# A change to a kernel

A Trainium2 kernel in Tile. Each change is traced through the code before it is run; then its result is given, and at the end why.

## The inputs

From the reference program:

~~~python
kernel_name = 'mk_sandwich_d1_jaxref_r4_4ece8e'
~~~

The reference program's inputs, by name, type and shape:

~~~text
L0_attn_x: float32 [16, 512, 256]
L0_attn_in_proj_w: float32 [1288, 256]
L0_attn_conv_w: float32 [768, 4]
L0_attn_conv_b: float32 [768]
L0_attn_dt_bias: float32 [8]
L0_attn_A_log: float32 [8]
L0_attn_D: float32 [8]
L0_attn_norm_w: float32 [512]
L0_attn_out_proj_w: float32 [256, 512]
L0_ffn_W1: float32 [1024, 256]
L0_ffn_b1: float32 [1024]
L0_ffn_W2: float32 [256, 1024]
L0_ffn_b2: float32 [256]
~~~

## The kernel

This version passes the check below.

~~~python
from contextlib import ExitStack
import concourse.bass as bass
import concourse.tile as tile
from concourse import mybir
from concourse.masks import make_identity
from concourse._compat import with_exitstack
F32 = mybir.dt.float32
AF = mybir.ActivationFunctionType
ALU = mybir.AluOpType
AX = mybir.AxisListType
PSUM = bass.MemoryType.PSUM
P = 128
L = 512
NC = L // P
DM = 256
DI = 512
NST = 128
NH = 8
HD = 64
CONV = DI + 2 * NST
NCV = CONV // P
DPROJ = 2 * DI + 2 * NST + NH
FF = 1024
NF = FF // P
EPS = 1e-5
ATANH = [1.0 / k for k in (17, 15, 13, 11, 9, 7, 5, 3)]
@with_exitstack
def mamba_ffn_kernel(
    ctx: ExitStack,
    tc: tile.TileContext,
    x: bass.AP,
    w_in: bass.AP,
    conv_w: bass.AP,
    conv_b: bass.AP,
    dt_bias: bass.AP,
    a_log: bass.AP,
    d_skip: bass.AP,
    norm_w: bass.AP,
    w_out: bass.AP,
    w1: bass.AP,
    b1: bass.AP,
    w2: bass.AP,
    b2: bass.AP,
    out: bass.AP,
):
    nc = tc.nc
    NB = x.shape[0]
    const = ctx.enter_context(tc.tile_pool(name="const", bufs=1))
    io = ctx.enter_context(tc.tile_pool(name="io", bufs=4))
    sa = ctx.enter_context(tc.tile_pool(name="sa", bufs=2))
    three = ctx.enter_context(tc.tile_pool(name="three", bufs=3))
    one = ctx.enter_context(tc.tile_pool(name="one", bufs=1))
    big = ctx.enter_context(tc.tile_pool(name="big", bufs=4))
    sb = ctx.enter_context(tc.tile_pool(name="sb", bufs=2))
    small = ctx.enter_context(tc.tile_pool(name="small", bufs=3))
    ps_a = ctx.enter_context(tc.tile_pool(name="ps_a", bufs=2, space=PSUM))
    ps_tr = ctx.enter_context(tc.tile_pool(name="ps_tr", bufs=2, space=PSUM))
    ps_y = ctx.enter_context(tc.tile_pool(name="ps_y", bufs=2, space=PSUM))
    ps_c = ctx.enter_context(tc.tile_pool(name="ps_c", bufs=2, space=PSUM))
    xin = {}
    def load_x(b):
        xt = io.tile([P, NC, DM], F32, tag="xin", name=f"xin_{b}")
        nc.sync.dma_start(xt, x[b].rearrange("(c p) d -> p c d", p=P))
        xin[b] = xt
    load_x(0)
    ident = const.tile([P, P], F32)
    make_identity(nc, ident)
    ones = const.tile([P, P], F32)
    nc.gpsimd.memset(ones, 1.0)
    incl = const.tile([P, P], F32)
    nc.gpsimd.affine_select(
        out=incl, in_=ones, compare_op=ALU.is_ge, fill=0.0, base=0,
        pattern=[[1, P]], channel_multiplier=-1,
    )
    after = const.tile([P, P], F32)
    nc.gpsimd.affine_select(
        out=after, in_=ones, compare_op=ALU.is_gt, fill=0.0, base=0,
        pattern=[[-1, P]], channel_multiplier=1,
    )
    mhalf = const.tile([P, NC], F32)
    nc.gpsimd.memset(mhalf, -0.5)
    win_sb = const.tile([P, 2, DPROJ], F32)
    win_v = w_in.rearrange("(k p) n -> p k n", p=P)
    nc.sync.dma_start(win_sb[:, :, DI : DI + CONV], win_v[:, :, DI : DI + CONV])
    cw_sb = const.tile([P, NCV, 4], F32)
    nc.scalar.dma_start(cw_sb, conv_w)
    cb_sb = const.tile([P, NCV], F32)
    nc.scalar.dma_start(cb_sb, conv_b)
    nc.sync.dma_start(win_sb[:, :, 0:DI], win_v[:, :, 0:DI])
    nc.sync.dma_start(win_sb[:, :, DI + CONV :], win_v[:, :, DI + CONV :])
    dtb = const.tile([P, NH], F32)
    nc.scalar.dma_start(dtb, dt_bias.partition_broadcast(P))
    alog = const.tile([P, NH], F32)
    nc.scalar.dma_start(alog, a_log.partition_broadcast(P))
    dsk = const.tile([P, NH], F32)
    nc.scalar.dma_start(dsk, d_skip.partition_broadcast(P))
    nw_sb = const.tile([P, DI // P], F32)
    nc.scalar.dma_start(nw_sb, norm_w)
    b1_sb = const.tile([P, NF], F32)
    nc.scalar.dma_start(b1_sb, b1)
    b2_sb = const.tile([P, DM], F32)
    nc.scalar.dma_start(b2_sb, b2.partition_broadcast(P))
    wo_sb = const.tile([P, DI // P, DM], F32)
    nc.sync.dma_start(wo_sb, w_out.rearrange("(k p) n -> p k n", p=P))
    w1_sb = const.tile([P, 2, FF], F32)
    nc.sync.dma_start(w1_sb, w1.rearrange("(k p) n -> p k n", p=P))
    w2_sb = const.tile([P, NF, DM], F32)
    nc.sync.dma_start(w2_sb, w2.rearrange("(k p) n -> p k n", p=P))
    negA = const.tile([P, NH], F32)
    nc.scalar.activation(negA, alog, AF.Exp)
    nc.vector.tensor_scalar_mul(negA, negA, -1.0)
    def fold_norm():
        for k in range(DI // P):
            nc.vector.tensor_scalar_mul(wo_sb[:, k, :], wo_sb[:, k, :], nw_sb[:, k : k + 1])
    def ternary(w, n):
        part = small.tile([P, 1], F32, tag="tpart", name=f"tpart_{n}")
        nc.vector.tensor_reduce(part, w, AX.XY, ALU.add, apply_absolute_value=True)
        tot = ps_tr.tile([P, 512], F32, tag="tr", name=f"ttot_{n}")
        nc.tensor.matmul(tot[:, 0:1], ones, part, start=True, stop=True)
        half = small.tile([P, 1], F32, tag="thalf", name=f"thalf_{n}")
        nc.vector.tensor_scalar(half, tot[:, 0:1], 1.0 / (DM * FF), 1e-8, ALU.mult, ALU.max)
        nc.vector.tensor_scalar_mul(half, half, 0.5)
        nhalf = small.tile([P, 1], F32, tag="tnhalf", name=f"tnhalf_{n}")
        nc.vector.tensor_scalar_mul(nhalf, half, -1.0)
        flat = w.rearrange("p k n -> p (k n)")
        for q in range(2):
            wq = flat[:, q * 1024 : (q + 1) * 1024]
            low = one.tile([P, 1024], F32, tag="r", name=f"tlow_{n}_{q}")
            nc.vector.tensor_scalar(low, wq, nhalf, None, ALU.is_lt)
            nc.vector.scalar_tensor_tensor(low, wq, half, low, ALU.is_gt, ALU.subtract)
            nc.vector.tensor_sub(low, low, wq)
            nc.vector.tensor_add(wq, wq, low)
    def row_stats(src, name):
        st = small.tile([P, NC, 6], F32, tag="st", name=f"st_{name}")
        mv = small.tile([P, NC, 2], F32, tag="mv", name=f"mv_{name}")
        for c in range(NC):
            nc.vector.bn_stats(st[:, c, :], src[:, c, :])
            nc.vector.bn_aggr(mv[:, c, :], st[:, c, :])
        rs = small.tile([P, NC], F32, tag="rs", name=f"rs_{name}")
        nc.vector.tensor_scalar_add(rs, mv[:, :, 1], EPS)
        nc.gpsimd.tensor_tensor(rs, rs, mhalf, ALU.pow)
        return mv, rs
    def normalized(dst, src, name):
        mv, rs = row_stats(src, name)
        for c in range(NC):
            nc.vector.tensor_scalar(
                dst[:, c, :], src[:, c, :], mv[:, c, 0:1], rs[:, c : c + 1],
                ALU.subtract, ALU.mult,
            )
    def transposed(dst, src, name):
        for k in range(2):
            pt = ps_tr.tile([P, 512], F32, tag="tr", name=f"pt_{name}_{k}")
            for c in range(NC):
                nc.tensor.transpose(
                    pt[:, c * P : (c + 1) * P], src[:, c, k * P : (k + 1) * P], ident
                )
            nc.scalar.copy(dst[:, k, :], pt)
    def heads(t):
        return t.rearrange("p (h d) -> p h d", h=NH)
    def stage_a(b):
        if b + 1 < NB:
            load_x(b + 1)
        x1 = three.tile([P, NC, DM], F32, tag="x1", name=f"x1_{b}")
        normalized(x1, xin[b], f"a{b}")
        x1T = one.tile([P, 2, L], F32, tag="x1T", name=f"x1T_{b}")
        transposed(x1T, x1, f"a{b}")
        yield 0.9
        pdt = ps_tr.tile([P, 512], F32, tag="tr", name=f"pdt_{b}")
        for c in range(NC):
            for k in range(2):
                nc.tensor.matmul(
                    pdt[:, c * NH : (c + 1) * NH],
                    x1T[:, k, c * P : (c + 1) * P],
                    win_sb[:, k, DI + CONV :],
                    start=(k == 0), stop=(k == 1),
                )
        dt = sa.tile([P, NC, NH], F32, tag="dt", name=f"dt_{b}")
        nc.vector.tensor_tensor(
            dt, pdt[:, 0 : NC * NH].rearrange("p (c h) -> p c h", c=NC),
            dtb.unsqueeze(1).to_broadcast([P, NC, NH]), ALU.add,
        )
        yield 1.7
        xbc = sa.tile([P, NCV, L], F32, tag="xbc", name=f"xbc_{b}")
        zs = three.tile([P, NC, DI], F32, tag="zs", name=f"zs_{b}")
        seqs[b] = dict(x1=x1, dt=dt, xbc=xbc, zs=zs)
        for m in range(NCV):
            pm = ps_a.tile([P, L], F32, tag="a", name=f"pm_{b}_{m}")
            for k in range(2):
                nc.tensor.matmul(
                    pm, win_sb[:, k, DI + m * P : DI + (m + 1) * P], x1T[:, k, :],
                    start=(k == 0), stop=(k == 1),
                )
            cv = sb.tile([P, L], F32, tag="cv", name=f"cv_{b}_{m}", bufs=3)
            nc.scalar.activation(cv, pm, AF.Copy, scale=cw_sb[:, m, 3:4])
            for j in range(1, 4):
                nc.vector.scalar_tensor_tensor(
                    cv[:, j:], pm[:, 0 : L - j], cw_sb[:, m, 3 - j : 4 - j], cv[:, j:],
                    ALU.mult, ALU.add,
                )
            yield 1.7
            if m < NC:
                pz = ps_a.tile([P, L], F32, tag="a", name=f"pz_{b}_{m}")
                for k in range(2):
                    nc.tensor.matmul(
                        pz, x1T[:, k, m * P : (m + 1) * P], win_sb[:, k, 0:DI],
                        start=(k == 0), stop=(k == 1),
                    )
                nc.scalar.activation(zs[:, m, :], pz, AF.Silu)
            nc.scalar.activation(xbc[:, m, :], cv, AF.Silu, bias=cb_sb[:, m : m + 1])
            if m < NC:
                yield 1.7
    def stage_b1(b):
        dt = seqs[b]["dt"]
        e = small.tile([P, NC, NH], F32, tag="sp_e", name=f"sp_e_{b}")
        nc.vector.scalar_tensor_tensor(e, dt, -1.0, dt, ALU.mult, ALU.max)
        nc.scalar.activation(e, e, AF.Exp, scale=-1.0)
        z = small.tile([P, NC, NH], F32, tag="sp_z", name=f"sp_z_{b}")
        nc.vector.tensor_scalar_add(z, e, 2.0)
        nc.vector.reciprocal(z, z)
        nc.vector.tensor_mul(z, z, e)
        nc.vector.tensor_mul(e, z, z)
        acc = small.tile([P, NC, NH], F32, tag="sp_a", name=f"sp_a_{b}")
        nc.vector.tensor_scalar_mul(acc, e, ATANH[0])
        for k in ATANH[1:]:
            nc.vector.scalar_tensor_tensor(acc, acc, k, e, ALU.add, ALU.mult)
        nc.vector.scalar_tensor_tensor(acc, acc, 1.0, z, ALU.add, ALU.mult)
        nc.vector.tensor_scalar_max(dt, dt, 0.0)
        nc.vector.scalar_tensor_tensor(dt, acc, 2.0, dt, ALU.mult, ALU.add)
        a = small.tile([P, NC, NH], F32, tag="a", name=f"a_{b}")
        nc.vector.tensor_tensor(a, dt, negA.unsqueeze(1).to_broadcast([P, NC, NH]), ALU.mult)
        pd = ps_tr.tile([P, 512], F32, tag="tr", name=f"pd_{b}")
        W = NC * NH
        af = a.rearrange("p c h -> p (c h)")
        for i, tri in enumerate((incl, after, ones)):
            nc.tensor.matmul(pd[:, i * W : (i + 1) * W], tri, af, start=True, stop=True)
        dec = small.tile([P, 3, NC, NH], F32, tag="dec", name=f"dec_{b}")
        nc.scalar.activation(dec.rearrange("p i c h -> p (i c h)"), pd[:, 0 : 3 * W], AF.Exp)
        yield 0.5
        mts = []
        for c in range(NC):
            n = f"{b}_{c}"
            r = one.tile([P, NH, P], F32, tag="r", name=f"r_{n}")
            nc.gpsimd.tensor_tensor(
                r, incl.unsqueeze(1).to_broadcast([P, NH, P]),
                a[:, c, :].unsqueeze(2).to_broadcast([P, NH, P]), ALU.mult,
            )
            mt = big.tile([P, NH, P], F32, tag="mt", name=f"mt_{n}")
            for q in range(2):
                hs = slice(4 * q, 4 * q + 4)
                pe = ps_a.tile([P, 512], F32, tag="a", name=f"pe_{n}_{q}")
                nc.tensor.matmul(
                    pe, after, r[:, hs, :].rearrange("p h t -> p (h t)"), start=True, stop=True
                )
                nc.scalar.activation(mt[:, hs, :].rearrange("p h t -> p (h t)"), pe, AF.Exp)
                yield 0.85
            mts.append(mt)
        seqs[b].update(dec=dec, mts=mts)
    def stage_b2(b):
        s = seqs[b]
        dt, xbc, zs, dec, mts = s["dt"], s["xbc"], s["zs"], s["dec"], s["mts"]
        def over_d(t):
            return t.unsqueeze(2).to_broadcast([P, NH, HD])
        ss = small.tile([P, NC], F32, tag="ss", name=f"ss_{b}")
        def prepare(c):
            n = f"{b}_{c}"
            tok = slice(c * P, (c + 1) * P)
            px = ps_tr.tile([P, 512], F32, tag="tr", name=f"px_{n}")
            for m in range(4):
                nc.tensor.transpose(px[:, m * P : (m + 1) * P], xbc[:, m, tok], ident)
            xdt = sb.tile([P, DI], F32, tag="xdt", name=f"xdt_{n}")
            nc.vector.tensor_tensor(heads(xdt), heads(px), over_d(dt[:, c, :]), ALU.mult)
            xd = sb.tile([P, DI], F32, tag="xd", name=f"xd_{n}")
            nc.vector.tensor_tensor(heads(xd), heads(px), over_d(dsk), ALU.mult)
            pg = ps_tr.tile([P, 512], F32, tag="tr", name=f"pg_{n}")
            nc.tensor.matmul(pg[:, 0:P], xbc[:, 4, tok], xbc[:, 5, tok], start=True, stop=True)
            nc.tensor.transpose(pg[:, P : 2 * P], xbc[:, 4, tok], ident)
            cbt = sb.tile([P, P], F32, tag="cbt", name=f"cbt_{n}")
            nc.vector.tensor_tensor(cbt, pg[:, 0:P], incl, ALU.mult)
            bT = xend = None
            if c < NC - 1:
                bT = sb.tile([P, P], F32, tag="bT", name=f"bT_{n}")
                nc.vector.tensor_copy(bT, pg[:, P : 2 * P])
                xend = sb.tile([P, DI], F32, tag="xend", name=f"xend_{n}")
                nc.gpsimd.tensor_tensor(
                    heads(xend), heads(xdt), over_d(dec[:, 1, c, :]), ALU.mult
                )
            nc.vector.tensor_tensor(
                mts[c], mts[c], cbt.unsqueeze(1).to_broadcast([P, NH, P]), ALU.mult
            )
            return xdt, xd, bT, xend
        state = None
        ready = prepare(0)
        yield 0.8
        for c in range(NC):
            n = f"{b}_{c}"
            tok = slice(c * P, (c + 1) * P)
            xdt, xd, bT, xend = ready
            if c < NC - 1:
                pst = ps_y.tile([P, DI], F32, tag="y", name=f"pst_{n}")
                nc.tensor.matmul(pst, bT, xend, start=True, stop=True)
                nstate = sb.tile([P, DI], F32, tag="state", name=f"state_{n}")
                if c == 0:
                    nc.vector.tensor_copy(nstate, pst)
                else:
                    nc.gpsimd.tensor_tensor(
                        heads(nstate), heads(state), over_d(dec[:, 2, c, :]), ALU.mult
                    )
                    nc.vector.tensor_tensor(nstate, pst, nstate, ALU.add)
                yield 0.9
                ready = prepare(c + 1)
                yield 0.8
            py = ps_y.tile([P, DI], F32, tag="y", name=f"py_{n}")
            for h in range(NH):
                nc.tensor.matmul(
                    py[:, h * HD : (h + 1) * HD], mts[c][:, h, :], xdt[:, h * HD : (h + 1) * HD],
                    start=True, stop=True,
                )
            y = sb.tile([P, DI], F32, tag="yt", name=f"y_{n}")
            nc.vector.tensor_tensor(y, py, xd, ALU.add)
            yield 1.7
            if c > 0:
                pi = ps_y.tile([P, DI], F32, tag="y", name=f"pi_{n}")
                nc.tensor.matmul(pi, xbc[:, 5, tok], state, start=True, stop=True)
                yi = one.tile([P, DI], F32, tag="yi", name=f"yi_{n}")
                nc.vector.tensor_tensor(heads(yi), heads(pi), over_d(dec[:, 0, c, :]), ALU.mult)
                nc.vector.tensor_tensor(y, y, yi, ALU.add)
            nc.gpsimd.tensor_tensor(zs[:, c, :], y, zs[:, c, :], ALU.mult)
            sq = one.tile([P, DI], F32, tag="sq", name=f"sq_{n}")
            nc.scalar.activation(sq, zs[:, c, :], AF.Square, accum_out=ss[:, c : c + 1])
            if c < NC - 1:
                state = nstate
            if c > 0:
                yield 0.9
        rms = small.tile([P, NC], F32, tag="rms", name=f"rms_{b}")
        nc.vector.tensor_scalar(rms, ss, 1.0 / DI, EPS, ALU.mult, ALU.add)
        nc.gpsimd.tensor_tensor(rms, rms, mhalf, ALU.pow)
        s["rms"] = rms
    def stage_c1(b):
        s = seqs[b]
        g, rms, x1 = s["zs"], s["rms"], s["x1"]
        att = one.tile([P, NC, DM], F32, tag="att", name=f"att_{b}")
        for c in range(NC):
            pt = ps_tr.tile([P, 512], F32, tag="tr", name=f"pgt_{b}_{c}")
            for k in range(4):
                nc.tensor.transpose(
                    pt[:, k * P : (k + 1) * P], g[:, c, k * P : (k + 1) * P], ident
                )
            gT = sb.tile([P, 4, P], F32, tag="gT", name=f"gT_{b}_{c}")
            nc.scalar.copy(gT.rearrange("p k t -> p (k t)"), pt)
            yield 0.5
            po = ps_c.tile([P, L], F32, tag="c", name=f"po_{b}_{c}")
            for k in range(4):
                nc.tensor.matmul(
                    po[:, 0:DM], gT[:, k, :], wo_sb[:, k, :], start=(k == 0), stop=(k == 3)
                )
            nc.vector.scalar_tensor_tensor(
                att[:, c, :], po[:, 0:DM], rms[:, c : c + 1], x1[:, c, :], ALU.mult, ALU.add
            )
            yield 1.7
        x2 = one.tile([P, NC, DM], F32, tag="x2", name=f"x2_{b}")
        normalized(x2, att, f"c{b}")
        nc.vector.tensor_tensor(x2, x2, xin[b], ALU.add)
        yield 3.0
        x3 = one.tile([P, NC, DM], F32, tag="att", name=f"x3_{b}")
        normalized(x3, x2, f"f{b}")
        yield 3.0
        x3T = one.tile([P, 2, L], F32, tag="x3T", name=f"x3T_{b}")
        transposed(x3T, x3, f"f{b}")
        s.update(x2=x2, x3T=x3T)
        yield 0.9
    def stage_c2(b):
        s = seqs.pop(b)
        x2, x3T = s["x2"], s["x3T"]
        hT = one.tile([P, NF, L], F32, tag="hT", name=f"hT_{b}")
        for f in range(NF):
            ph = ps_c.tile([P, L], F32, tag="c", name=f"ph_{b}_{f}")
            for k in range(2):
                nc.tensor.matmul(
                    ph, w1_sb[:, k, f * P : (f + 1) * P], x3T[:, k, :],
                    start=(k == 0), stop=(k == 1),
                )
            nc.scalar.activation(hT[:, f, :], ph, AF.Gelu, bias=b1_sb[:, f : f + 1])
            yield 1.7
        o = one.tile([P, NC, DM], F32, tag="o", name=f"o_{b}")
        for c in range(NC):
            pf = ps_c.tile([P, L], F32, tag="c", name=f"pf_{b}_{c}")
            for f in range(NF):
                nc.tensor.matmul(
                    pf[:, 0:DM], hT[:, f, c * P : (c + 1) * P], w2_sb[:, f, :],
                    start=(f == 0), stop=(f == NF - 1),
                )
                if f == NF // 2 - 1:
                    yield 1.7
            nc.vector.tensor_tensor(o[:, c, :], pf[:, 0:DM], b2_sb, ALU.add)
            yield 1.7
        normalized(o, o, f"o{b}")
        nc.gpsimd.tensor_tensor(o, o, x2, ALU.add)
        nc.sync.dma_start(out[b].rearrange("(c p) d -> p c d", p=P), o)
        yield 0.1
    def chain(*stages):
        for st in stages:
            yield from st
    def interleave(*streams):
        live = [[g, w, lo, hi, 0.0] for g, w, lo, hi in streams]
        while live:
            at = [lo + (hi - lo) * done / w for _, w, lo, hi, done in live]
            i = at.index(min(at))
            step = next(live[i][0], None)
            if step is None:
                live.pop(i)
            else:
                live[i][4] += step
    seqs = {}
    A_WORK, B1_WORK, B2_WORK, C1_WORK, C2_WORK = 19.6, 7.3, 15.5, 15.7, 27.3
    with tc.manual_schedule(engines={mybir.EngineType.Activation}):
        interleave((stage_a(0), A_WORK, 0.0, 1.0))
        fold_norm()
        ternary(w1_sb, 1)
        ternary(w2_sb, 2)
        for i in range(NB + 1):
            first, second = [], []
            head = []
            work = 0.0
            if i < NB:
                head.append(stage_b1(i))
                work += B1_WORK
            if i + 1 < NB:
                head.append(stage_a(i + 1))
                work += A_WORK
            if head:
                first.append((chain(*head), work, 0.0, 1.0))
            if i > 0:
                first.append((stage_c1(i - 1), C1_WORK, 0.0, 0.7))
                second.append((stage_c2(i - 1), C2_WORK, 0.0, 1.0))
            if i < NB:
                second.append((stage_b2(i), B2_WORK, 0.0, 0.9))
            interleave(*first)
            interleave(*second)
def kernel(
    L0_attn_x, L0_attn_in_proj_w, L0_attn_conv_w, L0_attn_conv_b, L0_attn_dt_bias, L0_attn_A_log,
    L0_attn_D, L0_attn_norm_w, L0_attn_out_proj_w, L0_ffn_W1, L0_ffn_b1, L0_ffn_W2, L0_ffn_b2,
):
    import numpy as np
    import concourse.bacc as bacc
    from concourse.bass_utils import run_bass_kernel_spmd
    def columns(v):
        return np.asarray(v).reshape(-1, P).T
    laid_out = {
        "x": L0_attn_x,
        "w_in": np.asarray(L0_attn_in_proj_w).T,
        "conv_w": np.asarray(L0_attn_conv_w).reshape(NCV, P, 4).transpose(1, 0, 2),
        "conv_b": columns(L0_attn_conv_b),
        "dt_bias": L0_attn_dt_bias,
        "a_log": L0_attn_A_log,
        "d_skip": L0_attn_D,
        "norm_w": columns(L0_attn_norm_w),
        "w_out": np.asarray(L0_attn_out_proj_w).T,
        "w1": np.asarray(L0_ffn_W1).T,
        "b1": columns(L0_ffn_b1),
        "w2": np.asarray(L0_ffn_W2).T,
        "b2": L0_ffn_b2,
    }
    nc = bacc.Bacc("TRN2", target_bir_lowering=False, num_devices=1)
    arrays, args = {}, []
    for name, v in laid_out.items():
        v = np.ascontiguousarray(v)
        arrays[f"in_{name}"] = v
        args.append(
            nc.dram_tensor(f"in_{name}", v.shape, mybir.dt.from_np(v.dtype), kind="ExternalInput").ap()
        )
    shape = arrays["in_x"].shape
    args.append(nc.dram_tensor("out_0", shape, F32, kind="ExternalOutput").ap())
    with tile.TileContext(nc) as tc:
        mamba_ffn_kernel(tc, *args)
    r = run_bass_kernel_spmd(nc, [arrays], core_ids=[0])
    return r.results[0]["out_0"]
~~~

## The check

Each version is built for the chip and then run in the instruction-level simulator with its race detector on. The run must end, and the outputs must be finite and agree with the reference within bounds. A version can fail by a data race, a semaphore race, a deadlock, NaN or inf, wrong values, a read of memory that it has not written, or a refusal by the build. The simulator fills memory that was never written with NaN and refuses most reads of bytes that still belong to an earlier tile. Tile gives a tile its slot at its first write; tiles of one tag take their slots in the order in which the code first writes them, while other ready work may be reordered; a deadlock over slots is found when the kernel is built.

## Change 1, to the kernel above

~~~diff
--- before.py
+++ after.py
@@ -5,6 +5,7 @@
 from concourse.masks import make_identity
 from concourse._compat import with_exitstack
 F32 = mybir.dt.float32
+BF16 = mybir.dt.bfloat16
 AF = mybir.ActivationFunctionType
 ALU = mybir.AluOpType
 AX = mybir.AxisListType
@@ -46,13 +47,14 @@
     nc = tc.nc
     NB = x.shape[0]
     const = ctx.enter_context(tc.tile_pool(name="const", bufs=1))
-    io = ctx.enter_context(tc.tile_pool(name="io", bufs=4))
+    io = ctx.enter_context(tc.tile_pool(name="io", bufs=3))
     sa = ctx.enter_context(tc.tile_pool(name="sa", bufs=2))
     three = ctx.enter_context(tc.tile_pool(name="three", bufs=3))
     one = ctx.enter_context(tc.tile_pool(name="one", bufs=1))
     big = ctx.enter_context(tc.tile_pool(name="big", bufs=4))
     sb = ctx.enter_context(tc.tile_pool(name="sb", bufs=2))
     small = ctx.enter_context(tc.tile_pool(name="small", bufs=3))
+    dram = ctx.enter_context(tc.tile_pool(name="dram", bufs=2, space=bass.MemoryType.DRAM))
     ps_a = ctx.enter_context(tc.tile_pool(name="ps_a", bufs=2, space=PSUM))
     ps_tr = ctx.enter_context(tc.tile_pool(name="ps_tr", bufs=2, space=PSUM))
     ps_y = ctx.enter_context(tc.tile_pool(name="ps_y", bufs=2, space=PSUM))
@@ -62,7 +64,8 @@
         xt = io.tile([P, NC, DM], F32, tag="xin", name=f"xin_{b}")
         nc.sync.dma_start(xt, x[b].rearrange("(c p) d -> p c d", p=P))
         xin[b] = xt
-    load_x(0)
+    for b in range(min(3, NB)):
+        load_x(b)
     ident = const.tile([P, P], F32)
     make_identity(nc, ident)
     ones = const.tile([P, P], F32)
@@ -77,6 +80,19 @@
         out=after, in_=ones, compare_op=ALU.is_gt, fill=0.0, base=0,
         pattern=[[-1, P]], channel_multiplier=1,
     )
+    euler = const.tile([P, NC * NH], F32)
+    nc.gpsimd.memset(euler, 2.718281828459045)
+    rhs_e = const.tile([P, NC, NH, P], BF16)
+    nc.vector.memset(rhs_e.rearrange("p c h t -> p (c h t)"), 0.0)
+    for j in range(3):
+        for c in range(NC):
+            nc.gpsimd.affine_select(
+                out=rhs_e[:, c], in_=rhs_e[:, c], compare_op=ALU.not_equal, fill=-1.0, base=-j,
+                pattern=[[-3, NH], [0, P]], channel_multiplier=1,
+            )
+    lhs_e = const.tile([P, NC, P], BF16)
+    nc.vector.memset(lhs_e, 0.0)
+    nc.vector.memset(lhs_e[0:27], 1.0)
     mhalf = const.tile([P, NC], F32)
     nc.gpsimd.memset(mhalf, -0.5)
     win_sb = const.tile([P, 2, DPROJ], F32)
@@ -123,9 +139,10 @@
         nhalf = small.tile([P, 1], F32, tag="tnhalf", name=f"tnhalf_{n}")
         nc.vector.tensor_scalar_mul(nhalf, half, -1.0)
         flat = w.rearrange("p k n -> p (k n)")
+        work = one.tile([P, NF, L], F32, tag="hT", name=f"tlow_{n}")
         for q in range(2):
             wq = flat[:, q * 1024 : (q + 1) * 1024]
-            low = one.tile([P, 1024], F32, tag="r", name=f"tlow_{n}_{q}")
+            low = work[:, 2 * q : 2 * q + 2, :].rearrange("p f t -> p (f t)")
             nc.vector.tensor_scalar(low, wq, nhalf, None, ALU.is_lt)
             nc.vector.scalar_tensor_tensor(low, wq, half, low, ALU.is_gt, ALU.subtract)
             nc.vector.tensor_sub(low, low, wq)
@@ -158,8 +175,6 @@
     def heads(t):
         return t.rearrange("p (h d) -> p h d", h=NH)
     def stage_a(b):
-        if b + 1 < NB:
-            load_x(b + 1)
         x1 = three.tile([P, NC, DM], F32, tag="x1", name=f"x1_{b}")
         normalized(x1, xin[b], f"a{b}")
         x1T = one.tile([P, 2, L], F32, tag="x1T", name=f"x1T_{b}")
@@ -180,10 +195,31 @@
             dtb.unsqueeze(1).to_broadcast([P, NC, NH]), ALU.add,
         )
         yield 1.7
+        W = NC * NH
+        df = dt.rearrange("p c h -> p (c h)")
+        e = small.tile([P, W], F32, tag="sp_e", name=f"sp_e_{b}")
+        nc.vector.scalar_tensor_tensor(e, df, -1.0, df, ALU.mult, ALU.min)
+        nc.gpsimd.tensor_tensor(e, euler, e, ALU.pow)
+        z = small.tile([P, W], F32, tag="sp_z", name=f"sp_z_{b}")
+        nc.vector.tensor_scalar_add(z, e, 2.0)
+        nc.vector.reciprocal(z, z)
+        nc.vector.tensor_mul(z, z, e)
+        nc.vector.tensor_mul(e, z, z)
+        acc = small.tile([P, W], F32, tag="sp_a", name=f"sp_a_{b}")
+        nc.vector.tensor_scalar_mul(acc, e, ATANH[0])
+        for k in ATANH[1:]:
+            nc.vector.scalar_tensor_tensor(acc, acc, k, e, ALU.add, ALU.mult)
+        nc.vector.scalar_tensor_tensor(acc, acc, 1.0, z, ALU.add, ALU.mult)
+        nc.vector.tensor_scalar_max(df, df, 0.0)
+        nc.vector.scalar_tensor_tensor(df, acc, 2.0, df, ALU.mult, ALU.add)
+        a = small.tile([P, NC, NH], F32, tag="a", name=f"a_{b}")
+        nc.vector.tensor_tensor(a, dt, negA.unsqueeze(1).to_broadcast([P, NC, NH]), ALU.mult)
         xbc = sa.tile([P, NCV, L], F32, tag="xbc", name=f"xbc_{b}")
         zs = three.tile([P, NC, DI], F32, tag="zs", name=f"zs_{b}")
         seqs[b] = dict(x1=x1, dt=dt, xbc=xbc, zs=zs)
         for m in range(NCV):
+            if m == 4:
+                sums_of(b, a)
             pm = ps_a.tile([P, L], F32, tag="a", name=f"pm_{b}_{m}")
             for k in range(2):
                 nc.tensor.matmul(
@@ -209,52 +245,54 @@
             nc.scalar.activation(xbc[:, m, :], cv, AF.Silu, bias=cb_sb[:, m : m + 1])
             if m < NC:
                 yield 1.7
-    def stage_b1(b):
-        dt = seqs[b]["dt"]
-        e = small.tile([P, NC, NH], F32, tag="sp_e", name=f"sp_e_{b}")
-        nc.vector.scalar_tensor_tensor(e, dt, -1.0, dt, ALU.mult, ALU.max)
-        nc.scalar.activation(e, e, AF.Exp, scale=-1.0)
-        z = small.tile([P, NC, NH], F32, tag="sp_z", name=f"sp_z_{b}")
-        nc.vector.tensor_scalar_add(z, e, 2.0)
-        nc.vector.reciprocal(z, z)
-        nc.vector.tensor_mul(z, z, e)
-        nc.vector.tensor_mul(e, z, z)
-        acc = small.tile([P, NC, NH], F32, tag="sp_a", name=f"sp_a_{b}")
-        nc.vector.tensor_scalar_mul(acc, e, ATANH[0])
-        for k in ATANH[1:]:
-            nc.vector.scalar_tensor_tensor(acc, acc, k, e, ALU.add, ALU.mult)
-        nc.vector.scalar_tensor_tensor(acc, acc, 1.0, z, ALU.add, ALU.mult)
-        nc.vector.tensor_scalar_max(dt, dt, 0.0)
-        nc.vector.scalar_tensor_tensor(dt, acc, 2.0, dt, ALU.mult, ALU.add)
-        a = small.tile([P, NC, NH], F32, tag="a", name=f"a_{b}")
-        nc.vector.tensor_tensor(a, dt, negA.unsqueeze(1).to_broadcast([P, NC, NH]), ALU.mult)
-        pd = ps_tr.tile([P, 512], F32, tag="tr", name=f"pd_{b}")
+    def sums_of(b, a):
         W = NC * NH
         af = a.rearrange("p c h -> p (c h)")
+        pd = ps_tr.tile([P, 512], F32, tag="tr", name=f"pd_{b}")
         for i, tri in enumerate((incl, after, ones)):
             nc.tensor.matmul(pd[:, i * W : (i + 1) * W], tri, af, start=True, stop=True)
+        nc.tensor.matmul(pd[0:W, 3 * W : 3 * W + P], af, incl, start=True, stop=True)
+        sums = small.tile([P, 3, W], F32, tag="sums", name=f"sums_{b}")
+        nc.vector.tensor_copy(sums.rearrange("p i w -> p (i w)"), pd[:, 0 : 3 * W])
+        cum = pd[0:W, 3 * W : 3 * W + P]
+        cp = small.tile([W, 3, P], BF16, tag="cp", name=f"cp_{b}")
+        rest = small.tile([W, P], F32, tag="cr", name=f"cr_{b}")
+        nc.vector.tensor_copy(cp[:, 0, :], cum)
+        nc.vector.tensor_sub(rest, cum, cp[:, 0, :])
+        nc.vector.tensor_copy(cp[:, 1, :], rest)
+        nc.vector.tensor_sub(cp[:, 2, :], rest, cp[:, 1, :])
+        away = dram.tile([NC, NH, 3, P], BF16, tag="away", name=f"away_{b}")
+        nc.sync.dma_start(away.rearrange("c h j t -> (c h) j t"), cp)
+        nc.sync.dma_start(
+            lhs_e[0:24], away.rearrange("c h j t -> (h j) c t")
+        )
+        nc.sync.dma_start(
+            rhs_e[24:27].rearrange("j c h t -> j (c h) t"),
+            away.rearrange("c h j t -> j (c h) t"),
+        )
+        seqs[b]["sums"] = sums
+    def stage_b1(b):
+        s = seqs[b]
         dec = small.tile([P, 3, NC, NH], F32, tag="dec", name=f"dec_{b}")
-        nc.scalar.activation(dec.rearrange("p i c h -> p (i c h)"), pd[:, 0 : 3 * W], AF.Exp)
-        yield 0.5
+        nc.scalar.activation(
+            dec.rearrange("p i c h -> p (i c h)"), s["sums"].rearrange("p i w -> p (i w)"), AF.Exp
+        )
         mts = []
         for c in range(NC):
             n = f"{b}_{c}"
-            r = one.tile([P, NH, P], F32, tag="r", name=f"r_{n}")
-            nc.gpsimd.tensor_tensor(
-                r, incl.unsqueeze(1).to_broadcast([P, NH, P]),
-                a[:, c, :].unsqueeze(2).to_broadcast([P, NH, P]), ALU.mult,
-            )
             mt = big.tile([P, NH, P], F32, tag="mt", name=f"mt_{n}")
             for q in range(2):
                 hs = slice(4 * q, 4 * q + 4)
                 pe = ps_a.tile([P, 512], F32, tag="a", name=f"pe_{n}_{q}")
                 nc.tensor.matmul(
-                    pe, after, r[:, hs, :].rearrange("p h t -> p (h t)"), start=True, stop=True
+                    pe, lhs_e[:, c, :],
+                    rhs_e[:, c, hs, :].rearrange("p h t -> p (h t)"),
+                    start=True, stop=True,
                 )
                 nc.scalar.activation(mt[:, hs, :].rearrange("p h t -> p (h t)"), pe, AF.Exp)
-                yield 0.85
+                yield 0.25
             mts.append(mt)
-        seqs[b].update(dec=dec, mts=mts)
+        s.update(dec=dec, mts=mts)
     def stage_b2(b):
         s = seqs[b]
         dt, xbc, zs, dec, mts = s["dt"], s["xbc"], s["zs"], s["dec"], s["mts"]
@@ -284,8 +322,8 @@
                 nc.gpsimd.tensor_tensor(
                     heads(xend), heads(xdt), over_d(dec[:, 1, c, :]), ALU.mult
                 )
-            nc.vector.tensor_tensor(
-                mts[c], mts[c], cbt.unsqueeze(1).to_broadcast([P, NH, P]), ALU.mult
+            nc.vector.scalar_tensor_tensor(
+                mts[c], mts[c], 1.0, cbt.unsqueeze(1).to_broadcast([P, NH, P]), ALU.min, ALU.mult
             )
             return xdt, xd, bT, xend
         state = None
@@ -360,6 +398,8 @@
         x2 = one.tile([P, NC, DM], F32, tag="x2", name=f"x2_{b}")
         normalized(x2, att, f"c{b}")
         nc.vector.tensor_tensor(x2, x2, xin[b], ALU.add)
+        if b + 3 < NB:
+            load_x(b + 3)
         yield 3.0
         x3 = one.tile([P, NC, DM], F32, tag="att", name=f"x3_{b}")
         normalized(x3, x2, f"f{b}")
@@ -411,7 +451,7 @@
             else:
                 live[i][4] += step
     seqs = {}
-    A_WORK, B1_WORK, B2_WORK, C1_WORK, C2_WORK = 19.6, 7.3, 15.5, 15.7, 27.3
+    A_WORK, B1_WORK, B2_WORK, C1_WORK, C2_WORK = 19.6, 2.0, 15.5, 15.7, 27.3
     with tc.manual_schedule(engines={mybir.EngineType.Activation}):
         interleave((stage_a(0), A_WORK, 0.0, 1.0))
         fold_norm()
~~~

### Trace

1. The diff in order.
- `BF16` is added.
- `io` goes from 4 to 3 buffers of tag `xin`. A `dram` pool with 2 buffers appears.
- Three `load_x` calls run at the start.
- New `const` tiles: `euler` [128,32] F32, `rhs_e` [128,4,8,128] BF16, `lhs_e` [128,4,128] BF16.
- `ternary` scratch moves from tag `r` to tag `hT`.
- `stage_a` loses its `load_x(b + 1)`, gains the softplus with a GpSimd `pow`, and calls `sums_of` at `m == 4`.
- `sums_of` writes `pd` in bank tag `tr`, then `sums`, `cp`, `cr` in `small`, then `away` in DRAM, then rows 0:24 of `lhs_e` and 24:27 of `rhs_e`.
- `stage_b1` keeps `dec` and `mt`; `r` is gone.
- `prepare` gains `ALU.min` with 1.0. `stage_c1` gains `load_x(b + 3)`. `B1_WORK` becomes 2.0.

2. `xin` slots. Loads 0, 1, 2 fill three slots. `load_x(3)` follows `nc.vector.tensor_tensor(x2, x2, xin[b], ALU.add)` with b=0, the last read of `xin[0]`. It is traced in iteration i=1, while `stage_a(3)` is traced in i=2. In general `load_x(b+3)` is in i=b+1 and its reader in i=b+2. The dictionary entry exists and the slot is free, so no cycle forms.

3. Constant selectors. The affine value is p - 3h - j. `not_equal` keeps nonzero positions and fills -1 where p = 3h+j. For j=0, h=0 that is row 0; for j=1, h=4 row 13; for j=2, h=7 row 23. Rows 24 to 127 stay 0 from the memset. `lhs_e` is 0, then 1 in rows 0:27, and DMA later replaces rows 0:24. Every byte is written before the matmul reads it with K=128.

4. Softplus. `(df * -1) min df` is -|dt|; `euler` to that power is exp(-|dt|), the value the removed ACT exp gave. The base is positive, all three operands are SBUF F32, and the in-place write is element by element. The series is unchanged. `negA` is written before `stage_a(0)`. The reads of `dt` in `stage_b2` follow the update.

5. `pd` columns: 0..95 for the three sums, 96..223 for the new product, 896 bytes of a 2048-byte bank. The new matmul has lhsT `af` [128,32] and rhs `incl` [128,128], giving [32,128] on partitions 0:32. Does its `start=True` damage the earlier sums? The Trainium skill's page "PSUM — Partial Sum Buffer" says the flag clears bits and not data, and no group accumulates here. This closes.

6. Split. `cp[:,0]`, `cp[:,1]`, `cp[:,2]` hold about 24 bits of cum. Each `tensor_sub` takes at most one PSUM input. PSUM writes remain F32 and the BF16 outputs are in SBUF. No operand rule is broken.

7. DRAM views. `away` strides are c 3072, h 384, j 128, t 1. `(c h)` merges at 384 with count 32, matching `cp` row c*8+h. `(h j)` merges at 128 with count 24, matching row 3h+j. The third view is [3,32,128] on both sides, destination partitions 24..26. The SBUF destination steps partitions only in dim 0.

8. Is the DRAM write ordered before the two reads? All touch the tile `away`, so Tile records the read-after-write and generates the completion wait. `lhs_e` and `rhs_e` have one copy: `chain(*head)` traces all of `stage_b1(i)` before `stage_a(i+1)`, so the overwriting DMA depends on all eight matmuls of each batch. This closes.

9. Value of `pe[s,t]`: rows 0..23 give -cum_h[s], rows 24..26 give +cum_h[t]. For t >= s this is the old sum over s<k<=t. For t < s the exponent is positive instead of 0. The exp may be large, even inf if the inputs make the decay strong; `ALU.min` with 1.0 brings it to 1, and `cbt` is 0 there through `incl`. The clamp precedes the product, so no inf*0 arises. Whether an inf held only in `mt` would be flagged depends on inputs and a setting that are not printed.

10. `ternary` scratch: `work[:, 2*q : 2*q+2, :]` is [128,2,512], 1024 per partition, for q=0 and 1. Tag `hT` has one buffer; the two `work` tiles finish before `hT_0` is first written in i=1. ACT order holds: `dec_b` reads `sums_b`, produced one stage earlier without an ACT instruction that comes later.

11. Space. Growth per partition: `rhs_e` 8192, `lhs_e` 1024, `euler` 128, `sums` 3*384=1152, `cp` 3*768=2304, `cr` 3*512=1536, total 14336. Saved: one `xin` 4096 and `r` 4096. Net +6144. Is there room? The pools all stay open, so they add up, small tiles rounded to 32 bytes.
- `const`: four squares 2048; `win_sb` 2*1288*4=10304; `wo_sb` 4096; `w1_sb` and `w2_sb` 16384; `b2_sb` 1024; `cw_sb` 96; `mhalf`, `cb_sb`, `nw_sb` 96; `dtb`, `alog`, `dsk`, `b1_sb`, `negA` 160; subtotal 34208. The new tiles add 9344: 43552.
- `io` 12288. `sa`: 2*(128+12288)=24832. `three`: 3*(4096+8192)=36864.
- `one`: `x1T`, `att`, `x2`, `x3T`, `o` 20480; `yi`, `sq` 4096; `hT` 16384: 40960.
- `big` 16384.
- `sb`: `cv` 6144; `xdt`, `xd`, `xend`, `state`, `yt` 20480; `cbt`, `bT` 2048; `gT` 4096: 32768.
- `small`, per copy: three ternary scalars 96, `st` 96, `mv` 32, `rs` 32, `sp_e`, `sp_z`, `sp_a`, `a` 512, `dec` 384, `ss` and `rms` 64, then 1664 new: 2880, times 3 is 8640.
Total: 43552+12288+24832+36864+40960+16384+32768+8640 = 216288 bytes.

12. Limit. The Trainium skill's page "SBUF — State Buffer" gives 224 KiB active less 16 KiB of descriptor scratch, about 208 KiB, which is 212992 bytes. The total exceeds it by 3296. The same count for the earlier version is 216288-6144 = 210144, which fits with 2848 left, so the count agrees with a passing build. Rounding cannot close the gap: dropping every pad saves under 400 bytes. Partition count does not help `cp` and `cr`, since an allocation reserves its bytes on all partitions.

13. Weighing. Indexing, ordering, slot order and values all close. The possible inf in `mt` comes later and rests on inputs. The space excess is met first, at the build, on every schedule; its one uncertainty is the exact size of the reserve, given as approximate. The forecast is a refusal for lack of SBUF space.

Verdict before the run: the build refuses it (chance of passing: 29 in 100).

### Result

The version was refused by the build.

~~~text
ValueError: Not enough space for pool "small" with 8.4375 kb per partition, max_allocated=0 in MemoryType.SB. There was 5.0625 kb per partition left
  Pool allocated at kernel.py:56
  line 514, in kernel: mamba_ffn_kernel(tc, *args)
~~~

## Trying a fix

Steps 11 and 12 found it: the message's 8.4375 kb for "small" is the 8640 bytes counted there, against 5184 left. A repair must save 3456. Fewer copies of the short-lived `sums`, `cp`, `cr` and `dec` save 3712 and keep the design.

~~~diff
--- before.py
+++ after.py
@@ -253,9 +253,9 @@
             nc.tensor.matmul(pd[:, i * W : (i + 1) * W], tri, af, start=True, stop=True)
         nc.tensor.matmul(pd[0:W, 3 * W : 3 * W + P], af, incl, start=True, stop=True)
-        sums = small.tile([P, 3, W], F32, tag="sums", name=f"sums_{b}")
+        sums = small.tile([P, 3, W], F32, tag="sums", name=f"sums_{b}", bufs=1)
         nc.vector.tensor_copy(sums.rearrange("p i w -> p (i w)"), pd[:, 0 : 3 * W])
         cum = pd[0:W, 3 * W : 3 * W + P]
-        cp = small.tile([W, 3, P], BF16, tag="cp", name=f"cp_{b}")
-        rest = small.tile([W, P], F32, tag="cr", name=f"cr_{b}")
+        cp = small.tile([W, 3, P], BF16, tag="cp", name=f"cp_{b}", bufs=1)
+        rest = small.tile([W, P], F32, tag="cr", name=f"cr_{b}", bufs=1)
         nc.vector.tensor_copy(cp[:, 0, :], cum)
         nc.vector.tensor_sub(rest, cum, cp[:, 0, :])
@@ -274,5 +274,5 @@
     def stage_b1(b):
         s = seqs[b]
-        dec = small.tile([P, 3, NC, NH], F32, tag="dec", name=f"dec_{b}")
+        dec = small.tile([P, 3, NC, NH], F32, tag="dec", name=f"dec_{b}", bufs=2)
         nc.scalar.activation(
             dec.rearrange("p i c h -> p (i c h)"), s["sums"].rearrange("p i w -> p (i w)"), AF.Exp
~~~

`small` falls to 4928 bytes, 256 under the room left. The new waits point backwards: `dec_b` reads `sums_b` before `sums_of(b + 1)` is traced, `cp` and `cr` end within their call, and `stage_b2(b)` finishes with `dec_b` before `dec_{b+2}`. No slot cycle should form. The remaining risks are what the build error hid: an inf in `mt` if the simulator objects to it, or a refused view or operand. They weigh less than the closed sum. Chance of passing: 72 in 100.

The patched version produced NaN or inf.

~~~text
NonfiniteError: dt.float32@pe_0_0_0_382_set:[[512, 128], [1, 512]]_acted has 23 nonfinite elements, 0.03509521484375%
~~~

### A second try, on top of the first

The first fault is gone: the pools fit, and a fault that the refusal hid now shows. The message names the activation result of `pe_0_0_0`, with 23 nonfinite elements; 23 of 128*512 is its 0.0351 percent. `pe` holds cum[t] - cum[s]. With the old `incl` mask inside `r`, entries with t < s were 0; the new product of `lhs_e` and `rhs_e` makes them positive, and likely 23 pass the fp32 limit of Exp, near 88. `ALU.min` with 1.0 in `prepare` runs after the Exp, too late. A repair has to bound the exponent before the Exp. Capping `pe` at 0 in PSUM takes no SBUF, of which 256 bytes are left, and leaves the wanted entries, which are not positive.

~~~diff
--- before.py
+++ after.py
@@ -290,4 +290,5 @@
                     start=True, stop=True,
                 )
+                nc.vector.tensor_scalar(pe, pe, 0.0, None, ALU.min)
                 nc.scalar.activation(mt[:, hs, :].rearrange("p h t -> p (h t)"), pe, AF.Exp)
                 yield 0.25
~~~

Every exponent is now at most 0, so Exp stays within 0 to 1; entries with t < s become 1 and `cbt` zeroes them. The VectorE operand is one F32 PSUM tile, read and written in place, and Tile orders it between matmul and Exp. No tile or slot is added. What is left is the rounding of the three-part split against the bounds, and any fault in later stages not yet reached; both look small. Chance of passing: 85 in 100.

The patched version passed the check.

The run confirms both parts together: the pools fit, and no nonfinite value stopped it; the patched version was not run on a chip. The smaller buffers cure the refusal, and the cap removes the overflow in Exp. By the code, an inf there would have become 1 through `ALU.min` and then 0 through `cbt`, so the cap answers the simulator's stop at the intermediate value and is not meant to change the product in `prepare`. The patch gives up extra copies of `sums`, `cp`, `cr` and `dec`, and adds a VectorE step between each `pe` matmul and its Exp. `ALU.min` with 1.0 in `prepare` is no longer needed against overflow. The cap was not tested without the smaller buffers.

## Why change 1 failed

One rule decides the refusal, and a second decides the first try's failure. All SBUF pools stay open together, so the last one must fit in what the others leave. The refusal states that rule, and the Trainium skill's SBUF page gives the approximate size. Before the change the total was 6144 bytes smaller, which kept these lines inside it.

The second rule is arithmetic: a clamp after Exp cannot prevent an overflow inside Exp, and the simulator stops at the nonfinite result even where later code would discard it. Before the change, `incl` inside `r` zeroed the unwanted exponents before Exp. The new product dropped that mask and relied on `ALU.min` afterwards.

On a chip. The build refuses this version, so no program exists and nothing reaches a chip.

The trace in hindsight. Steps 11 and 12 decided the refusal; step 11's 8640 bytes for `small` agrees with the message exactly.
Step 12: "exceeds it by 3296" is right against the 212992 bytes it assumed, but the build's shortfall is 8640 - 5184 = 3456. Its "2848 left" for the earlier version would be 2688 if the same difference applies there. The 160 bytes between are either a lower limit or an allocation outside the printed tiles; the printed lines do not say which.
Step 12: "saves under 400 bytes" is false: the pads are 396 in `small` and 40 in `const`, 436 in all, still far below the shortfall.
Step 9 foresaw the inf in `mt` but left open whether it would be flagged; the first try's run flagged it.

To carry over. When a change adds constants and multi-buffered tiles to a nearly full SBUF, sum every open pool in bytes, multiply each tag by its `bufs`, and charge a tile with few partitions its full bytes per partition. When it also drops a mask ahead of an exponential, check the range of the exponents that the mask hid; if they can overflow, bound them before Exp, since this check stops at the nonfinite result even where a later clamp would discard it.
